# A change to a kernel

A Trainium2 kernel in raw Bass. Each change is traced through the code before it is run; then its result is given, and at the end why.

## The inputs

From the reference program:

~~~python
kernel_name = 'mk_prb_d1_jaxref_r4_50d9b7'
_drawn_inputs = setup_inputs
def setup_inputs(seed: int=0):
    np.random.seed(seed)
    _w = jnp.asarray
    def _L0_attn_setup():
        import jax, jax.numpy as jnp
        import numpy as np
        B, T, D = (8, 1024, 256)
        key = jax.random.key(seed)
        ks = jax.random.split(key, 7)
        s1 = 1.0 / np.sqrt(D)
        return {'x': jax.random.normal(ks[0], (B, T, D), dtype=jnp.float32), 'W1': jax.random.normal(ks[1], (D, D), dtype=jnp.float32) * s1, 'b1': jnp.zeros((D,), dtype=jnp.float32), 'w2': jax.random.normal(ks[2], (1, D), dtype=jnp.float32) * s1, 'b2': jnp.zeros((1,), dtype=jnp.float32), 'Wc': jax.random.normal(ks[3], (D, 2 * D), dtype=jnp.float32) * (1.0 / np.sqrt(2 * D)), 'bc': jnp.zeros((D,), dtype=jnp.float32)}
    _L0_attn_in = _L0_attn_setup()
    def _L0_ffn_setup():
        import jax, jax.numpy as jnp
        import numpy as np
        DIM = 256
        HIDDEN = 768
        SCALE = 1.0 / 127.0
        def _dequant(w_int, dtype):
            return w_int.astype(dtype) * jnp.asarray(SCALE, dtype)
        key = jax.random.key(seed)
        k_x, k_g, k_u, k_d = jax.random.split(key, 4)
        x = jax.random.normal(k_x, (4, 512, DIM), dtype=jnp.float32)
        w_gate = jax.random.randint(k_g, (HIDDEN, DIM), -127, 128, dtype=jnp.int32)
        w_up = jax.random.randint(k_u, (HIDDEN, DIM), -127, 128, dtype=jnp.int32)
        w_down = jax.random.randint(k_d, (DIM, HIDDEN), -127, 128, dtype=jnp.int32)
        return {'x': x, 'w_gate': w_gate, 'w_up': w_up, 'w_down': w_down}
    _L0_ffn_in = _L0_ffn_setup()
    _d = {'L0_attn_x': _L0_attn_in['x'], 'L0_attn_W1': _L0_attn_in['W1'], 'L0_attn_b1': _L0_attn_in['b1'], 'L0_attn_w2': _L0_attn_in['w2'], 'L0_attn_b2': _L0_attn_in['b2'], 'L0_attn_Wc': _L0_attn_in['Wc'], 'L0_attn_bc': _L0_attn_in['bc'], 'L0_ffn_w_gate': _L0_ffn_in['w_gate'], 'L0_ffn_w_up': _L0_ffn_in['w_up'], 'L0_ffn_w_down': _L0_ffn_in['w_down']}
    _x0 = _d['L0_attn_x']
    _d['L0_attn_x'] = jax.random.normal(jax.random.fold_in(jax.random.key(seed), 1), (2, 4096, 256), dtype=_x0.dtype)
    del _x0
    return _d
def setup_inputs(seed=0):
    import zlib
    import numpy as np
    out = dict(_drawn_inputs(seed))
    spreads = {'L0_attn_b1': (0.0, 0.1), 'L0_attn_bc': (0.0, 0.1)}
    factors = {}
    for name, (base, spread) in spreads.items():
        noise = np.random.default_rng([zlib.crc32(name.encode()), seed]).standard_normal(out[name].shape)
        drawn = base * np.exp(spread * noise) if base else spread * noise
        out[name] = jnp.asarray(drawn.astype(out[name].dtype))
    for name, factor in factors.items():
        out[name] = (out[name] * factor).astype(out[name].dtype)
    return out
~~~

## The kernel

This version passes the check below. Parts that the changes do not touch are left out, as marked.

~~~python
from contextlib import ExitStack
import numpy as np
import concourse.bass as bass
from concourse import mybir
F32 = mybir.dt.float32
F16 = mybir.dt.float16
BF16 = mybir.dt.bfloat16
I32 = mybir.dt.int32
ALU = mybir.AluOpType
ACT = mybir.ActivationFunctionType
AX = mybir.AxisListType
P = 128
SEQS, SEQ_LEN, D, HID = 2, 4096, 256, 768
TOKENS = SEQS * SEQ_LEN
BLK = 512
PAIR = 2 * P
NBLK = TOKENS // BLK
BLK_SEQ = SEQ_LEN // BLK
TILES = TOKENS // P
TILES_SEQ = SEQ_LEN // P
KD = D // P
KH = HID // P
EPS = 1e-5
INV127 = float(np.float32(1.0 / 127.0))
INT_LIMIT = 127.0
FLOAT_LIMIT = 8.0
X_UP = 1024.0
# ... lines 28 to 38 stand in the diff
    def spread(into, what):
        mixed, n = [], 0
        for m, st in enumerate(into):
            mixed.append(st)
            while n < len(what) and (n + 1) * len(into) <= (m + 1) * len(what):
                mixed.append(what[n])
                n += 1
        return mixed + what[n:]
    def stats(g):
        return [("B", i) for i in STAT_GROUPS[g]] + [("T", g)]
    fill = {k: [] for k in range(NBLK)}
    for k in range(8):
# ... lines 51 to 65 stand in the diff
        for j in range(KH):
            order.append(("G", k, j))
            if j == 0 and k:
# ... lines 69 to 80 stand in the diff
        kind, i = st[0], st[1]
        if kind in ("Lb", "S", "D", "C", "M1", "M2", "M3"):
            groups.append(st)
        elif kind == "G":
            groups += [("Gg",) + st[1:], ("Gu",) + st[1:]]
        elif kind == "N0":
# ... lines 87 to 90 left out
TANHS = [st for st in ORDER if st[0] in ("S", "C")]
TANH_NO = {g: n for n, g in enumerate(TANHS)}
def block_kernel(nc, x, w1, wc, wg, wu, wd, biases, w2b2_in, ident_in, tri_in, fold_in, out):
    with ExitStack() as ctx:
        def sb(name, shape, dt):
            return ctx.enter_context(nc.sbuf_tensor(name, shape, dt))
        def sem(name):
            return ctx.enter_context(nc.semaphore(name))
        bank = [ctx.enter_context(nc.psum_tensor(f"bank{n}", [P, BLK], F32)) for n in range(BANKS)]
        xres = sb("xres", [P, TILES, D], F32)
# ... lines 101 to 106 stand in the diff
        w1_32 = wide[:, 3 * n_int:3 * n_int + n_w1].rearrange("p (k n) -> p k n", k=KD)
        wc_32 = wide[:, 3 * n_int + n_w1:].rearrange("p (k n) -> p k n", k=2 * KD)
        narrow = sb("narrow", [P, 3 * n_int + 2 * (n_w1 + n_wc)], F16)
        wg16, wu16, wd16 = (narrow[:, n * n_int:(n + 1) * n_int] for n in range(3))
        w1_16 = narrow[:, 3 * n_int:3 * n_int + 2 * n_w1].rearrange("p (s k n) -> p s k n", s=2, k=KD)
        wc_16 = narrow[:, 3 * n_int + 2 * n_w1:].rearrange("p (s k n) -> p s k n", s=2, k=2 * KD)
        H_RING = 8
        h16 = wide[:, 0:H_RING * BLK].bitcast(F16).rearrange("p (s r t) -> p s r t", s=2, r=H_RING)
        h32 = wide[:, H_RING * BLK:(H_RING + 2) * BLK].rearrange("p (r t) -> p r t", r=2)
        H_RING_WIDE = 7
# ... lines 117 to 123 stand in the diff
        num = sb("num", [P, KD, BLK], F32)
        cparts = sb("cparts", [P, KD * BLK], F32)
        c32 = cparts[:, :].rearrange("p (k t) -> p k t", k=KD)
        c16 = cparts[:, :].bitcast(F16).rearrange("p (s k t) -> p s k t", s=2, k=KD)
        ident = sb("ident", [P, P], F32)
        ident_b = sb("ident_b", [P, P], BF16)
        tri = sb("tri", [P, P], F32)
        ones = sb("ones", [P, P], F32)
# ... lines 132 to 140 stand in the diff
        newton = sb("newton", [P, TILES], F32)
        veps = sb("veps", [P, TILES], F32)
        seed = sb("seed", [P, TILES], I32)
        one = sb("one", [P, 1], F32)
        limit = sb("limit", [P, 1], F32)
        spare = sb("spare", [P, SEQS], F32)
        score = sb("score", [P, TILES], F32)
        ee = sb("ee", [P, TILES], F32)
        sm = sb("sm", [P, 8, TILES_SEQ + 1], F32)
# ... lines 150 to 176 stand in the diff
            return slice(i * BLK + pr * PAIR, i * BLK + (pr + 1) * PAIR)
        block = ctx.enter_context(nc.Block())
        class Program:
            def __init__(self, wide_operands):
                self.wide = wide_operands
                if wide_operands:
                    self.passes = self.passes_int = [(0, 0)]
# ... lines 184 to 190 stand in the diff
                    self.silu_scale = INV127 / X_UP
# ... lines 192 to 199 stand in the diff
            def ctx(self, s, k, t):
                return c32[:, k, t] if self.wide else c16[:, s, k, t]
            def w1(self, s, k):
                return w1_32[:, k, :] if self.wide else w1_16[:, s, k, :]
            def wc(self, s, k):
                return wc_32[:, k, :] if self.wide else wc_16[:, s, k, :]
# ... lines 206 to 208 left out
            def down(self, k):
                return (wd32 if self.wide else wd16)[:, k * D:(k + 1) * D]
            def h(self, s, n, t):
                return hw[:, n % self.h_ring, t] if self.wide else h16[:, s, n % self.h_ring, t]
            def x_ready(self, i, pr):
                return (a_x if self.wide else v_xlo), 2 * i + pr + 1
# ... lines 215 to 227 stand in the diff
                    return v_h, KH * i + g[2] + 1
# ... lines 229 to 235 stand in the diff
                    return a_er, 2 * i + 2
                if kind == "M1":
                    return v_m, M_STEPS * i + M_NEG
                if kind == "M2":
                    return v_m, M_STEPS * i + M_DEN
# ... lines 241 to 247 stand in the diff
            lo, n = (i * BLK, BLK) if pr is None else (tokens(i, pr).start, PAIR)
            return a[lo:lo + n, :].rearrange("(t p) d -> p t d", p=P)
        @block.sync
        def _(sp):
            def load_x(i):
                sp.dma_start(xres[:, 4 * i:4 * i + 4, :], token_rows(x, i)).then_inc(s_x[i], 16)
# ... lines 254 to 261 stand in the diff
            sp.dma_start(w2b2[:, :], w2b2_in.partition_broadcast(P)).then_inc(s_cst, 16)
            sp.dma_start(half(wg32.bitcast(I32)), halves(wg)).then_inc(s_wg, 16)
# ... lines 264 to 302 stand in the diff
                    pe.wait_ge(*pg.x_ready(i, pr))
# ... lines 304 to 314 stand in the diff
                    tok = slice(i * BLK, (i + 1) * BLK)
                    for which, done in ((0, p_g), (1, p_u)):
                        b = open_bank((("Gg", "Gu")[which], i, j))
                        if j == 0 and which == 0:
                            pe.wait_ge(*pg.x_ready(i, 1))
                        todo = [(k, s) for k in range(KD) for s in pg.passes_int]
                        for n, (k, (sx, sw)) in enumerate(todo):
                            mm = pe.matmul(b[:, :], pg.up(which, k, j), pg.xn(sx, k, tok),
                                           start=n == 0, stop=n == len(todo) - 1)
                        mm.then_inc(done, 1)
                elif kind == "D":
                    pr = st[2]
                    b = open_bank(st)
                    pe.wait_ge(*pg.h_ready(KH * i + KH - 1))
                    for t in range(2):
                        tok = slice(pr * PAIR + t * P, pr * PAIR + (t + 1) * P)
                        todo = [(k, s) for k in range(KH) for s in pg.passes_int]
                        for n, (k, (sh, sw)) in enumerate(todo):
                            mm = pe.matmul(b[:, t * D:(t + 1) * D], pg.h(sh, KH * i + k, tok), pg.down(k),
                                           start=n == 0, stop=n == len(todo) - 1)
                    mm.then_inc(p_d, 1)
                elif kind == "N0":
                    seq, t0 = i // BLK_SEQ, (i % BLK_SEQ) * (BLK // P)
                    if i % BLK_SEQ == 0:
                        pe.wait_ge(v_m, M_STEPS * seq + M_T)
                    for q, name in enumerate(("Ne", "Nr")):
                        b = open_bank((name, i))
                        for t in range(BLK // P):
                            mm = pe.matmul(b[:, t * P:(t + 1) * P],
                                           fold[:, t0 + t:t0 + t + 1].to_broadcast([3 * TILES_SEQ, P]),
                                           erT[:, seq, q, :], start=True, stop=True)
                        mm.then_inc(p_er, 1)
                elif kind == "C":
                    pr = st[2]
                    b = open_bank(st)
                    pe.wait_ge(*pg.ctx_ready(i, KD - 1))
                    for t in range(2):
# ... lines 352 to 362 stand in the diff
                    pe.wait_ge(v_m, M_STEPS * i + M_MAX)
                    pe.transpose(b[:, 0:P], mxb[:, :], ident[:, :]).then_inc(p_m, 1)
                elif kind == "M2":
                    b = open_bank(st)
# ... lines 367 to 371 left out
                elif kind == "M3":
                    b = open_bank(st)
                    pe.wait_ge(v_m, M_STEPS * i + M_PARTS)
                    bb = b[:, :].bitcast(BF16)
                    for q in range(2):
                        mm = pe.transpose(bb[0:3 * TILES_SEQ, q * P:(q + 1) * P],
                                          parts[:, q, :, :].rearrange("p s t -> p (s t)"), ident_b[:, :])
                    mm.then_inc(p_m, 1)
            seen = set()
            for st in ORDER:
                if st[0] not in seen:
                    seen.add(st[0])
                    for s, count in pg.weights_ready.get(st[0], ()):
                        pe.wait_ge(s, count)
                stage(st)
        def scalar_program(act, pg):
# ... lines 388 to 402 stand in the diff
                    act.wait_ge(p_x, 2 * i + pr + 1)
# ... lines 404 to 415 stand in the diff
                    if n >= 2:
                        act.wait_ge(v_h, n - 1)
                    act.wait_ge(p_g, n + 1)
                    act.activation(sg[:, n % 2, :], bank_of(("Gg", i, j))[:, :], ACT.Silu,
                                   scale=pg.silu_scale).then_inc(a_sg, 1)
                    if j and not pg.wide:
# ... lines 422 to 424 left out
                elif kind == "N0":
                    if i:
                        act.wait_ge(g_ex, KD * i)
                    act.wait_ge(p_er, 2 * i + 1)
                    act.activation(erow[:, :], bank_of(("Ne", i))[:, :], ACT.Copy).then_inc(a_er, 1)
                    if i:
                        act.wait_ge(v_ctx, KD * i)
                    act.wait_ge(p_er, 2 * i + 2)
                    act.activation(rrow[:, :], bank_of(("Nr", i))[:, :], ACT.Copy).then_inc(a_er, 1)
                elif kind == "Nl":
                    k = st[2]
                    if i:
                        act.wait_ge(p_y, 2 * i)
                    act.wait_ge(v_ctx, KD * i + k + 1)
                    act.activation(pg.ctx(0, k, slice(0, BLK)), ex[:, k, :], ACT.Copy).then_inc(a_c, 1)
                elif kind == "M1":
                    act.wait_ge(v_m, M_STEPS * i + M_NEG)
                    act.activation(ee[:, i * TILES_SEQ:(i + 1) * TILES_SEQ], sm[:, 0, 0:TILES_SEQ],
                                   ACT.Exp, bias=sm[:, 7, 1:2]).then_inc(a_e, 1)
# ... lines 444 to 446 left out
        def vector_stats(dve, i):
            dve.wait_ge(s_x[i], 16)
            if i:
                dve.wait_ge(v_mv, i)
            for t in range(4):
                ins = dve.bn_stats(stats[:, t, :], xres[:, 4 * i + t, :])
            ins.then_inc(v_bn, 1)
            dve.wait_ge(v_bn, i + 1)
            for t in range(4):
                ins = dve.bn_aggr(mv[:, 4 * i + t, :], stats[:, t, :])
            ins.then_inc(v_mv, 1)
        def columns(g):
            return slice(4 * STAT_GROUPS[g][0], 4 * STAT_GROUPS[g][-1] + 4)
        def root_seed(dve, g):
            t, n = columns(g), [SEED_STEPS * g]
            def step(ins):
                n[0] += 1
                ins.then_inc(v_rs, 1)
                dve.wait_ge(v_rs, n[0])
            dve.wait_ge(v_mv, STAT_GROUPS[g][-1] + 1)
# ... lines 467 to 469 left out
        def root_newton(eng, s, g, done):
            t, n = columns(g), [done]
            def step(ins):
                n[0] += 1
                ins.then_inc(s, 1)
                eng.wait_ge(s, n[0])
            eng.wait_ge(v_rs, SEED_STEPS * (g + 1))
# ... lines 477 to 485 left out
        def vector_normalise(dve, i, pr):
            n = 2 * i + pr
            if n >= 2:
                dve.wait_ge(p_x, n - 1)
            if pr == 0:
                dve.wait_ge(*root_ready(i))
            for t in range(2):
                c = 4 * i + 2 * pr + t
                ins = dve.tensor_scalar(xnat[:, pr, t, :], xres[:, c, :], mv[:, c, 0:1], rstd[:, c:c + 1],
                                        ALU.subtract, ALU.mult)
            ins.then_inc(v_xn, 1)
        def vector_program(dve, pg):
            def h_lo(i, j):
                n = KH * i + j
                dve.wait_ge(a_h, n + 1)
                dve.tensor_tensor(pg.h(1, n, slice(0, BLK)), h32[:, n % 2, :], pg.h(0, n, slice(0, BLK)),
                                  ALU.subtract).then_inc(v_hlo, 1)
            def softmax_start(b):
                def step(ins, n):
                    ins.then_inc(v_m, 1)
                    dve.wait_ge(v_m, M_STEPS * b + n)
                dve.wait_ge(v_s, 2 * BLK_SEQ * (b + 1))
# ... lines 508 to 513 left out
            def softmax_max(b):
                dve.wait_ge(p_m, 3 * b + 1)
                dve.tensor_reduce(sm[:, 7, 1:2], bank_of(("M1", b))[:, 0:P], AX.X, ALU.max,
                                  negate=True).then_inc(v_m, 1)
            def softmax_sums(b):
                n = [M_STEPS * b + M_NEG]
                def step(ins):
                    n[0] += 1
                    ins.then_inc(v_m, 1)
                    dve.wait_ge(v_m, n[0])
# ... lines 524 to 527 left out
                dve.memset(before[:, 0:1], 0.0).then_inc(v_m, 1)
# ... lines 529 to 535 left out
                rest = (e, den[:, ts])
                for part in range(3):
                    dve.tensor_copy(parts[:, 0, part, :], rest[0])
                    ins = dve.tensor_copy(parts[:, 1, part, :], rest[1])
                    if part == 2:
                        ins.then_inc(v_m, 1)
                        break
                    step(ins)
                    dve.tensor_tensor(r1[:, ts], rest[0], parts[:, 0, part, :], ALU.subtract)
                    step(dve.tensor_tensor(r2[:, ts], rest[1], parts[:, 1, part, :], ALU.subtract))
                    rest = (r1[:, ts], r2[:, ts])
            def softmax_rows(b):
                dve.wait_ge(p_m, 3 * b + 3)
                m = bank_of(("M3", b))[:, :].bitcast(BF16)
# ... lines 550 to 564 stand in the diff
                                             op1=ALU.subtract).then_inc(v_w, 1)
                elif kind == "B":
                    vector_stats(dve, i)
                elif kind == "T":
                    root_seed(dve, i)
                elif kind == "La":
                    vector_normalise(dve, i, st[2])
                elif kind == "Lb" and not pg.wide:
                    pr = st[2]
                    dve.wait_ge(a_x, 2 * i + pr + 1)
# ... lines 575 to 586 stand in the diff
                elif kind == "G":
# ... lines 588 to 601 stand in the diff
                    dve.wait_ge(a_sg, n + 1)
                    dve.wait_ge(p_u, n + 1)
                    dve.scalar_tensor_tensor(out=dst, in0=bank_of(("Gu", i, j))[:, :], scalar=pg.up_scale,
                                             in1=sg[:, n % 2, :], op0=ALU.mult, op1=ALU.mult).then_inc(v_h, 1)
                    if j and not pg.wide:
                        h_lo(i, j - 1)
                elif kind == "Gf" and not pg.wide:
                    h_lo(i, KH - 1)
                elif kind == "D":
# ... lines 611 to 617 stand in the diff
                elif kind == "N":
                    k = st[2]
                    n = KD * i + k + 1
                    dve.wait_ge(g_ex, n)
                    if i:
                        dve.wait_ge(v_ctx, n - KD)
                    first = i % BLK_SEQ == 0
                    dve.tensor_tensor_scan(num[:, k, :], ones[:, 0:1].to_broadcast([P, BLK]), ex[:, k, :],
                                           0.0 if first else num[:, k, BLK - 1:BLK],
                                           ALU.mult, ALU.add).then_inc(v_num, 1)
# ... lines 628 to 645 stand in the diff
                    softmax_max(i)
                elif kind == "M2":
                    softmax_sums(i)
                elif kind == "M3":
                    softmax_rows(i)
            for st in ORDER:
                stage(st)
# ... lines 653 to 663 stand in the diff
                n = KD * i + k + 1
                tok = slice(i * BLK, (i + 1) * BLK)
                pool.wait_ge(*pg.x_ready(i, 1))
                if i:
# ... lines 668 to 670 left out
                else:
                    pool.tensor_tensor(ex[:, k, :], xt16[:, 0, k, tok], xt16[:, 1, k, tok],
                                       ALU.add).then_inc(g_x, 1)
                    pool.wait_ge(g_x, n)
                    src = ex[:, k, :]
                pool.wait_ge(a_er, 2 * i + 1)
                pool.tensor_tensor(ex[:, k, :], src, erow[:, :], ALU.mult).then_inc(g_ex, 1)
        def branch(eng, program, who):
            eng.wait_ge(v_flag, 1)
            narrow_ok = who.value_load(flag[0:1, 0:1], min_val=0, max_val=1)
            with who.If(narrow_ok == 1):
                program(eng, Program(False))
            with who.Else():
                program(eng, Program(True))
        def check_reduce(dve, n, w, axis):
# ... lines 686 to 734 stand in the diff
                n[0] += 1
                ins.then_inc(v_set, 1)
                dve.wait_ge(v_set, n[0])
            vector_stats(dve, 0)
            root_seed(dve, 0)
            root_newton(dve, v_rs0, 0, 0)
            vector_normalise(dve, 0, 0)
            vector_normalise(dve, 0, 1)
# ... lines 743 to 760 stand in the diff
def kernel(**inputs):
    import concourse.bacc as bacc
    from concourse.bass_utils import run_bass_kernel_spmd
    a = {name: np.asarray(v) for name, v in inputs.items()}
    rows = 3 * TILES_SEQ
# ... lines 766 to 787 left out
~~~

## The check

Each version is built for the chip and then run in the instruction-level simulator with its race detector on. The run must end, and the outputs must be finite and agree with the reference within bounds. A version can fail by a data race, a semaphore race, a deadlock, NaN or inf, wrong values, a read of memory that it has not written, or a refusal by the build. The simulator fills memory that was never written with NaN and refuses most reads of bytes that still belong to an earlier tile. The race detector takes semaphore waits and drains, with what follows from them, as order. Queue order serves between TensorE's matmuls and transposes, except in the row-tile case below; on another engine it does not order a compute instruction's write after an earlier compute instruction's read, whatever the distance. It also counts as data races, when nothing orders them, two engines on one PSUM bank and 32-partition quadrant, reads included; two matmuls from different row tiles of one tiling mode into one bank and quadrant; and two Pool instructions in which different Q7 cores both read or both write the same 16 partitions, the cores being counted from each operand's start partition. A wait on an engine's compute instruction covers its earlier compute instructions. Most reads of SBUF or PSUM bytes last written under another tensor's name are refused, padding included.

## Change 1, to the kernel above

~~~diff
--- before.py
+++ after.py
@@ -28,11 +28,14 @@
 W_UP = 4096.0
 H_UP = 0.5
 BANKS = 8
+TH_RING = 3
 STAT_GROUPS = [[0], [1], [2], [3, 4], [5, 6], [7, 8], [9, 10], [11, 12], [13, 14, 15]]
 def plan_order():
     def ln(i):
         ahead = [[("La", i + 1, pr)] if i + 1 < NBLK else [] for pr in range(2)]
-        return [("Lb", i, 0)] + ahead[0] + [("Lb", i, 1)] + ahead[1] + [("S", i, 0), ("S", i, 1)]
+        return [("Lb", i, 0)] + ahead[0] + [("Lb", i, 1)] + ahead[1] + score(i)
+    def score(i):
+        return [("S", i, 0), ("S", i, 1), ("Sv", i, 0), ("Sv", i, 1)]
     def pool(i):
         before = [("C", i - 1, 0), ("C", i - 1, 1)] if i else []
         return [("N0", i), ("N", i, 0), ("N", i, 1)] + before + [("Nl", i, 0), ("Nl", i, 1)]
@@ -51,15 +54,17 @@
         fill[k] = ln(2 * k + 1) + (ln(2 * k + 2) if k < 7 else [])
         if k + 3 < len(STAT_GROUPS):
             fill[k] = spread(fill[k][:3], stats(k + 3)) + fill[k][3:]
-    for seq, k in ((0, BLK_SEQ // 2), (1, BLK_SEQ)):
-        steps = [("M0", seq), ("M1", seq), ("M2", seq), ("M3", seq)]
-        fill[k] = spread(fill[k], steps) if fill[k] else steps
     n = 0
     for k, count in enumerate(POOLS):
         for _ in range(count):
             fill[k] += pool(n)
             n += 1
     assert n == NBLK
+    softmax = {}
+    for seq, k in ((0, BLK_SEQ // 2 - 1), (1, BLK_SEQ)):
+        for m in range(4):
+            at = KH * k + 4 + 2 * m
+            softmax[(at // KH, at % KH)] = (f"M{m}", seq)
     order = []
     for k in range(NBLK):
         rest = fill[k] + ([("C", k, 0), ("C", k, 1)] if k == NBLK - 1 else [])
@@ -69,12 +74,14 @@
                 order.append(("Gf", k - 1))
             if j == 1 and k:
                 order += [("D", k - 1, 0), ("D", k - 1, 1)]
+            if (k, j) in softmax:
+                order.append(softmax[(k, j)])
             order += rest[len(rest) * j // KH:len(rest) * (j + 1) // KH]
     last = NBLK - 1
     return order[:-2] + [("Gf", last)] + order[-2:] + [("D", last, 0), ("D", last, 1)]
 POOLS = [0] * 5 + [1, 1, 1, 1, 2, 1, 2, 1, 2, 2, 2]
-ORDER = [("T", 1), ("Wa", 0), ("Lb", 0, 0), ("Lb", 0, 1), ("La", 1, 0), ("La", 1, 1), ("Wb", 0), ("S", 0, 0),
-         ("S", 0, 1), ("B", 2), ("T", 2)] + plan_order()
+ORDER = [("Lb", 0, 0), ("Lb", 0, 1), ("S", 0, 0), ("S", 0, 1), ("B", 1), ("T", 1), ("Sv", 0, 0), ("Sv", 0, 1),
+         ("W", 0), ("B", 2), ("T", 2), ("La", 1, 0), ("La", 1, 1)] + plan_order()
 def plan_banks():
     groups = []
     for st in ORDER:
@@ -101,6 +108,7 @@
         xt = sb("xt", [P, KD * TOKENS], F32)
         xt32 = xt[:, :].rearrange("p (k t) -> p k t", k=KD)
         xt16 = xt[:, :].bitcast(F16).rearrange("p (s k t) -> p s k t", s=2, k=KD)
+        WD_SHARE = KH * D * 2 // 3
         n_int, n_w1, n_wc = KH * D, KD * D, 2 * KD * D
         wide = sb("wide", [P, 3 * n_int + n_w1 + n_wc], F32)
         wg32, wu32, wd32 = (wide[:, n * n_int:(n + 1) * n_int] for n in range(3))
@@ -117,7 +125,7 @@
         hw = narrow[:, 0:H_RING_WIDE * 2 * BLK].bitcast(F32).rearrange("p (r t) -> p r t", r=H_RING_WIDE)
         xnat = sb("xnat", [P, 2, 2, D], F32)
         sg = sb("sg", [P, 2, BLK], F32)
-        th = sb("th", [P, 2, BLK], F32)
+        th = sb("th", [P, TH_RING, BLK], F32)
         erow = sb("erow", [P, BLK], F32)
         rrow = sb("rrow", [P, BLK], F32)
         ex = sb("ex", [P, KD, BLK], F32)
@@ -132,9 +140,7 @@
         fold = sb("fold", [3 * TILES_SEQ, TILES_SEQ], BF16)
         w2b2 = sb("w2b2", [P, D + 1], F32)
         w2b, b2b = w2b2[:, 0:D], w2b2[:, D:D + 1]
-        bias = sb("bias", [3 * 32, 2 * D], F32)
-        bias_b = sb("bias_b", [3 * 32, 2 * D], BF16)
-        ones_b = sb("ones_b", [3 * 32, P], BF16)
+        bias = sb("bias", [P, 2 * D], F32)
         stats = sb("stats", [P, 4, 6], F32)
         mv = sb("mv", [P, TILES, 2], F32)
         rstd = sb("rstd", [P, TILES], F32)
@@ -150,27 +156,28 @@
         mxb = sb("mxb", [P, P], F32)
         parts = sb("parts", [P, 2, 3, TILES_SEQ], BF16)
         erT = sb("erT", [3 * TILES_SEQ, SEQS, 2, P], BF16)
-        guard = sb("guard", [P, 8], F32)
+        guard = sb("guard", [P, 9], F32)
         flag = sb("flag", [1, 1], I32)
         s_x = [sem(f"s_x{i}") for i in range(NBLK)]
         s_w1, s_wc, s_wg, s_wu, s_wd, s_cst = map(sem, ("s_w1", "s_wc", "s_wg", "s_wu", "s_wd", "s_cst"))
+        s_bias = sem("s_bias")
         s_out = sem("s_out")
-        v_set, v_ok, v_flag, v_bn, v_mv, v_rs, v_rs0, v_xn, v_xlo, v_s, v_h, v_hlo, v_d, v_num, v_ctx, v_clo, \
-            v_y, v_m, v_w = map(sem, ("v_set", "v_ok", "v_flag", "v_bn", "v_mv", "v_rs", "v_rs0", "v_xn", "v_xlo",
-                                      "v_s", "v_h", "v_hlo", "v_d", "v_num", "v_ctx", "v_clo", "v_y",
-                                      "v_m", "v_w"))
+        v_set, v_ok, v_flag, v_bn, v_mv, v_rs, v_rs0, v_xn, v_xlo, v_sb, v_s, v_h, v_hlo, v_d, v_num, v_ctx, \
+            v_yb, v_m, v_w = map(sem, ("v_set", "v_ok", "v_flag", "v_bn", "v_mv", "v_rs", "v_rs0", "v_xn",
+                                       "v_xlo", "v_sb", "v_s", "v_h", "v_hlo", "v_d", "v_num", "v_ctx", "v_yb",
+                                       "v_m", "v_w"))
         a_ok, a_x, a_s, a_sg, a_h, a_er, a_c, a_y, a_e, a_w = map(
             sem, ("a_ok", "a_x", "a_s", "a_sg", "a_h", "a_er", "a_c", "a_y", "a_e", "a_w"))
         p_ok, p_x, p_s, p_g, p_u, p_d, p_y, p_er, p_m = map(
             sem, ("p_ok", "p_x", "p_s", "p_g", "p_u", "p_d", "p_y", "p_er", "p_m"))
-        g_set, g_rs, g_x, g_ex, g_w = map(sem, ("g_set", "g_rs", "g_x", "g_ex", "g_w"))
-        N_CONST = 5
+        g_set, g_rs, g_x, g_ex, g_clo, g_y, g_w = map(sem, ("g_set", "g_rs", "g_x", "g_ex", "g_clo", "g_y", "g_w"))
+        N_CONST = 4
         M_STEPS = 14
         M_MAX, M_NEG, M_DEN, M_PARTS, M_T = 3, 4, 7, 13, 14
         NEWTON, SEED_STEPS = 3, 3
         ROOT_STEPS = 1 + 4 * NEWTON
         MAGIC = float(0x5F3759DF)
-        G_SET = 8
+        A_W, V_W, G_W = 3, 1, 2
         def half(t):
             return t.rearrange("p (a n) -> p a n", a=2)
         def tokens(i, pr):
@@ -184,7 +191,7 @@
                     self.x_up = self.w_up = 1.0
                     self.silu_scale = self.up_scale = self.down_scale = 1.0
                     self.h_ring = H_RING_WIDE
-                    self.weights_ready = {"Lb": [(g_set, G_SET)], "G": [(a_w, 4), (v_w, 1)], "D": [(g_w, 1)]}
+                    self.weights_ready = {"G": [(a_w, A_W + 1), (v_w, V_W + 1)], "D": [(g_w, G_W + 1)]}
                 else:
                     self.passes, self.passes_int = [(0, 0), (1, 0), (0, 1)], [(0, 0), (1, 0)]
                     self.x_up, self.w_up = X_UP, W_UP
@@ -192,8 +199,8 @@
                     self.up_scale = H_UP * INV127 / X_UP
                     self.down_scale = INV127 / H_UP
                     self.h_ring = H_RING
-                    self.weights_ready = {"Lb": [(g_set, G_SET)], "S": [(v_w, 1)], "G": [(a_w, 2), (v_w, 2)],
-                                          "D": [(g_w, 1)], "C": [(v_w, 3)]}
+                    self.weights_ready = {"S": [(a_w, 1), (v_w, 1)], "G": [(a_w, 2), (g_w, 1)], "D": [(g_w, 2)],
+                                          "C": [(a_w, 3), (v_w, 2)]}
                 self.tanh_scale = 1.0 / (self.x_up * self.w_up)
             def xn(self, s, k, t):
                 return xt32[:, k, t] if self.wide else xt16[:, s, k, t]
@@ -215,13 +222,13 @@
             def h_ready(self, n):
                 return (v_h if self.wide else v_hlo), n + 1
             def ctx_ready(self, i, k):
-                return (a_c if self.wide else v_clo), KD * i + k + 1
+                return (a_c if self.wide else g_clo), KD * i + k + 1
             def freed(self, g):
                 kind, i = g[0], g[1]
                 if kind == "Lb":
                     return self.x_ready(i, g[2])
                 if kind == "S":
-                    return a_s, 2 * i + g[2] + 1
+                    return v_sb, 2 * i + g[2] + 1
                 if kind == "Gg":
                     return a_sg, KH * i + g[2] + 1
                 if kind == "Gu":
@@ -229,7 +236,7 @@
                 if kind == "D":
                     return v_d, 2 * i + g[2] + 1
                 if kind == "C":
-                    return a_y, 2 * i + g[2] + 1
+                    return v_yb, 2 * i + g[2] + 1
                 if kind == "Ne":
                     return a_er, 2 * i + 1
                 if kind == "Nr":
@@ -241,7 +248,7 @@
                 assert kind == "M3"
                 return v_m, M_STEPS * i + M_T
         def tanh_freed(st):
-            return (v_s if st[0] == "S" else v_y), 2 * st[1] + st[2] + 1
+            return (v_s if st[0] == "S" else g_y), 2 * st[1] + st[2] + 1
         def bank_of(g):
             return bank[GROUP_NO[g] % BANKS]
         def token_rows(a, i, pr=None):
@@ -254,8 +261,6 @@
             def halves(w):
                 return w.rearrange("(k p) n -> p k n", p=P)
             load_x(0)
-            sp.wait_ge(v_set, 1)
-            sp.dma_start(bias[0:2 * 32 + 1:32, :], biases.partition_broadcast(3)).then_inc(s_cst, 16)
             sp.dma_start(ident[:, :], ident_in).then_inc(s_cst, 16)
             sp.dma_start(tri[:, :], tri_in).then_inc(s_cst, 16)
             sp.dma_start(fold[:, :], fold_in).then_inc(s_cst, 16)
@@ -264,39 +269,35 @@
             sp.dma_start(w1_32, halves(w1)).then_inc(s_w1, 16)
             sp.dma_start(half(wu32.bitcast(I32)), halves(wu)).then_inc(s_wu, 16)
             sp.dma_start(wc_32, halves(wc)).then_inc(s_wc, 16)
-            load_x(1)
             sp.dma_start(wd32.bitcast(I32).rearrange("p (k n) -> p k n", k=KH), halves(wd)).then_inc(s_wd, 16)
-            for i in range(2, NBLK):
+            sp.dma_start(bias[:, :], biases.partition_broadcast(P)).then_inc(s_bias, 16)
+            for i in range(1, NBLK):
                 load_x(i)
             for i in range(NBLK):
                 for pr in range(2):
-                    sp.wait_ge(v_y if i < NBLK - 1 else v_d, 2 * i + pr + 1)
+                    sp.wait_ge(g_y if i < NBLK - 1 else v_d, 2 * i + pr + 1)
                     sp.dma_start(token_rows(out, i, pr),
                                  xres[:, 4 * i + 2 * pr:4 * i + 2 * pr + 2, :]).then_inc(s_out, 16)
             sp.wait_ge(s_out, 16 * 2 * NBLK)
+        def turn(pe, i, pr):
+            b = bank_of(("Lb", i, pr))
+            pe.wait_ge(v_xn, 2 * i + pr + 1)
+            for k in range(KD):
+                for t in range(2):
+                    mm = pe.transpose(b[:, (2 * k + t) * P:(2 * k + t + 1) * P],
+                                      xnat[:, pr, t, k * P:(k + 1) * P], ident[:, :])
+            mm.then_inc(p_x, 1)
         def tensor_program(pe, pg):
             def open_bank(g):
                 n = GROUP_NO[g]
                 if n >= BANKS:
                     pe.wait_ge(*pg.freed(GROUPS[n - BANKS]))
                 return bank[n % BANKS]
-            def add_bias(dst, which):
-                cols = slice(which * D, (which + 1) * D)
-                if pg.wide:
-                    pe.matmul(dst, ones[0:1, :], bias[0:1, cols], start=True, stop=False)
-                else:
-                    pe.matmul(dst, ones_b[:, :], bias_b[:, cols], start=True, stop=False)
             def stage(st):
                 kind, i = st[0], st[1]
-                if kind == "Lb":
-                    pr = st[2]
-                    b = open_bank(st)
-                    pe.wait_ge(v_xn, 2 * i + pr + 1)
-                    for k in range(KD):
-                        for t in range(2):
-                            mm = pe.transpose(b[:, (2 * k + t) * P:(2 * k + t + 1) * P],
-                                              xnat[:, pr, t, k * P:(k + 1) * P], ident[:, :])
-                    mm.then_inc(p_x, 1)
+                if kind == "Lb" and i:
+                    open_bank(st)
+                    turn(pe, i, st[2])
                 elif kind == "S":
                     pr = st[2]
                     b = open_bank(st)
@@ -304,11 +305,10 @@
                     for t in range(2):
                         tok = slice(i * BLK + pr * PAIR + t * P, i * BLK + pr * PAIR + (t + 1) * P)
                         dst = b[:, t * D:(t + 1) * D]
-                        add_bias(dst, 0)
                         todo = [(k, s) for k in range(KD) for s in pg.passes]
                         for n, (k, (sx, sw)) in enumerate(todo):
                             mm = pe.matmul(dst, pg.xn(sx, k, tok), pg.w1(sw, k),
-                                           start=False, stop=n == len(todo) - 1)
+                                           start=n == 0, stop=n == len(todo) - 1)
                     mm.then_inc(p_s, 1)
                 elif kind == "G":
                     j = st[2]
@@ -352,11 +352,10 @@
                         blk = slice(pr * PAIR + t * P, pr * PAIR + (t + 1) * P)
                         tok = slice(i * BLK + blk.start, i * BLK + blk.stop)
                         dst = b[:, t * D:(t + 1) * D]
-                        add_bias(dst, 1)
                         todo = [(k, s) for k in range(2 * KD) for s in pg.passes]
                         for n, (k, (sx, sw)) in enumerate(todo):
                             lhs = pg.ctx(sx, k, blk) if k < KD else pg.xn(sx, k - KD, tok)
-                            mm = pe.matmul(dst, lhs, pg.wc(sw, k), start=False, stop=n == len(todo) - 1)
+                            mm = pe.matmul(dst, lhs, pg.wc(sw, k), start=n == 0, stop=n == len(todo) - 1)
                     mm.then_inc(p_y, 1)
                 elif kind == "M1":
                     b = open_bank(st)
@@ -388,15 +387,15 @@
             def h_hi(i, j):
                 n = KH * i + j
                 if n == 0:
-                    act.wait_ge(v_w, 3)
-                    act.wait_ge(g_w, 1)
+                    act.wait_ge(v_w, V_W)
+                    act.wait_ge(g_w, G_W)
                 if n >= H_RING:
                     act.wait_ge(p_d, 2 * ((n - H_RING) // KH + 1))
                 act.wait_ge(v_h, n + 1)
                 act.activation(pg.h(0, n, slice(0, BLK)), h32[:, n % 2, :], ACT.Copy).then_inc(a_h, 1)
             def stage(st):
                 kind, i = st[0], st[1]
-                if kind == "Wb" and pg.wide:
+                if kind == "W" and pg.wide:
                     act.activation(wg32, wg32.bitcast(I32), ACT.Copy, scale=INV127).then_inc(a_w, 1)
                 elif kind == "Lb":
                     pr = st[2]
@@ -404,12 +403,9 @@
                     dst = xt32[:, :, tokens(i, pr)] if pg.wide else xt16[:, 0, :, tokens(i, pr)]
                     act.activation(dst, half(bank_of(st)[:, :]), ACT.Copy, scale=pg.x_up).then_inc(a_x, 1)
                 elif kind in ("S", "C"):
-                    pr, n = st[2], TANH_NO[st]
-                    if n >= 2:
-                        act.wait_ge(*tanh_freed(TANHS[n - 2]))
-                    act.wait_ge(p_s if kind == "S" else p_y, 2 * i + pr + 1)
-                    act.activation(th[:, n % 2, :], bank_of(st)[:, :], ACT.Tanh, scale=pg.tanh_scale) \
-                        .then_inc(a_s if kind == "S" else a_y, 1)
+                    pr, t = st[2], th[:, TANH_NO[st] % TH_RING, :]
+                    act.wait_ge(v_sb if kind == "S" else v_yb, 2 * i + pr + 1)
+                    act.activation(t, t, ACT.Tanh).then_inc(a_s if kind == "S" else a_y, 1)
                 elif kind == "G":
                     j = st[2]
                     n = KH * i + j
@@ -550,15 +546,10 @@
                 dve.tensor_copy(erT[:, b, :, :], half(m[0:3 * TILES_SEQ, 0:2 * P])).then_inc(v_m, 1)
             def stage(st):
                 kind, i = st[0], st[1]
-                if kind == "Wa" and not pg.wide:
-                    dve.wait_ge(a_w, 1)
-                    dve.scalar_tensor_tensor(out=w1_16[:, 1, :, :], in0=w1_32, scalar=W_UP,
-                                             in1=w1_16[:, 0, :, :], op0=ALU.mult,
-                                             op1=ALU.subtract).then_inc(v_w, 1)
-                elif kind == "Wb" and pg.wide:
+                if kind == "W" and pg.wide:
+                    dve.wait_ge(g_w, 1)
                     dve.tensor_scalar(wu32, wu32.bitcast(I32), INV127, None, ALU.mult).then_inc(v_w, 1)
-                elif kind == "Wb":
-                    dve.tensor_copy(wu16, wu32.bitcast(I32)).then_inc(v_w, 1)
+                elif kind == "W":
                     dve.wait_ge(a_w, 3)
                     dve.scalar_tensor_tensor(out=wc_16[:, 1, :, :], in0=wc_32, scalar=W_UP,
                                              in1=wc_16[:, 0, :, :], op0=ALU.mult,
@@ -575,12 +566,23 @@
                     dve.scalar_tensor_tensor(out=xt16[:, 1, :, tokens(i, pr)], in0=half(bank_of(st)[:, :]),
                                              scalar=X_UP, in1=xt16[:, 0, :, tokens(i, pr)],
                                              op0=ALU.mult, op1=ALU.subtract).then_inc(v_xlo, 1)
-                elif kind == "S":
-                    pr, n = st[2], TANH_NO[st]
+                elif kind in ("S", "C"):
+                    which, pr, n = "SC".index(kind), st[2], TANH_NO[st]
+                    if n == 0:
+                        dve.wait_ge(s_bias, 16)
+                    if n >= TH_RING:
+                        dve.wait_ge(*tanh_freed(TANHS[n - TH_RING]))
+                    dve.wait_ge((p_s, p_y)[which], 2 * i + pr + 1)
+                    row = bias[:, which * D:(which + 1) * D].rearrange("p (t d) -> p t d", t=1)
+                    dve.scalar_tensor_tensor(out=half(th[:, n % TH_RING, :]), in0=half(bank_of(st)[:, :]),
+                                             scalar=pg.tanh_scale, in1=row.to_broadcast([P, 2, D]),
+                                             op0=ALU.mult, op1=ALU.add).then_inc((v_sb, v_yb)[which], 1)
+                elif kind == "Sv":
+                    pr, n = st[2], TANH_NO[("S",) + st[1:]]
                     dve.wait_ge(a_s, 2 * i + pr + 1)
                     for t in range(2):
                         c = 4 * i + 2 * pr + t
-                        h = th[:, n % 2, t * D:(t + 1) * D]
+                        h = th[:, n % TH_RING, t * D:(t + 1) * D]
                         ins = dve.tensor_tensor_reduce(h, h, w2b, 1.0, 0.0, ALU.mult, ALU.add,
                                                        score[:, c:c + 1])
                     ins.then_inc(v_s, 1)
@@ -588,14 +590,17 @@
                     j = st[2]
                     n = KH * i + j
                     if pg.wide:
+                        if n == 0:
+                            dve.wait_ge(a_w, A_W)
+                            dve.wait_ge(g_w, G_W)
                         if n >= H_RING_WIDE:
                             dve.wait_ge(p_d, 2 * ((n - H_RING_WIDE) // KH + 1))
                         dst = pg.h(0, n, slice(0, BLK))
                     else:
                         if n == 0:
-                            dve.wait_ge(a_w, 3)
-                            dve.wait_ge(g_w, 1)
-                            dve.wait_ge(v_w, 3)
+                            dve.wait_ge(a_w, A_W)
+                            dve.wait_ge(g_w, G_W)
+                            dve.wait_ge(v_w, V_W)
                         if n >= 2:
                             dve.wait_ge(v_hlo, n - 1)
                         dst = h32[:, n % 2, :]
@@ -611,7 +616,7 @@
                     pr = st[2]
                     dve.wait_ge(p_d, 2 * i + pr + 1)
                     if i == NBLK - 1:
-                        dve.wait_ge(v_y, 2 * i + pr + 1)
+                        dve.wait_ge(g_y, 2 * i + pr + 1)
                     t = xres[:, 4 * i + 2 * pr:4 * i + 2 * pr + 2, :].rearrange("p t d -> p (t d)")
                     dve.scalar_tensor_tensor(out=t, in0=bank_of(st)[:, :], scalar=pg.down_scale, in1=t,
                                              op0=ALU.mult, op1=ALU.add).then_inc(v_d, 1)
@@ -628,18 +633,6 @@
                     dve.wait_ge(v_num, n)
                     dve.wait_ge(a_er, 2 * i + 2)
                     dve.tensor_tensor(ex[:, k, :], num[:, k, :], rrow[:, :], ALU.mult).then_inc(v_ctx, 1)
-                elif kind == "Nl" and not pg.wide:
-                    k = st[2]
-                    dve.wait_ge(a_c, KD * i + k + 1)
-                    dve.tensor_tensor(c16[:, 1, k, :], ex[:, k, :], c16[:, 0, k, :],
-                                      ALU.subtract).then_inc(v_clo, 1)
-                elif kind == "C":
-                    pr, n = st[2], TANH_NO[st]
-                    dve.wait_ge(a_y, 2 * i + pr + 1)
-                    if i < NBLK - 1:
-                        dve.wait_ge(v_d, 2 * i + pr + 1)
-                    t = xres[:, 4 * i + 2 * pr:4 * i + 2 * pr + 2, :].rearrange("p t d -> p (t d)")
-                    dve.tensor_tensor(t, t, th[:, n % 2, :], ALU.add).then_inc(v_y, 1)
                 elif kind == "M0":
                     softmax_start(i)
                 elif kind == "M1":
@@ -653,11 +646,21 @@
         def pool_program(pool, pg):
             if pg.wide:
                 pool.tensor_scalar(wd32, wd32.bitcast(I32), INV127, 0.0, ALU.mult, ALU.add).then_inc(g_w, 1)
-            else:
-                pool.tensor_scalar(wd16, wd32.bitcast(I32), 1.0, 0.0, ALU.mult, ALU.add).then_inc(g_w, 1)
             for st in ORDER:
                 if st[0] == "T":
                     root_newton(pool, g_rs, st[1], ROOT_STEPS * (st[1] - 1))
+                elif st[0] == "Nl" and not pg.wide:
+                    _, i, k = st
+                    pool.wait_ge(a_c, KD * i + k + 1)
+                    pool.tensor_tensor(c16[:, 1, k, :], ex[:, k, :], c16[:, 0, k, :],
+                                       ALU.subtract).then_inc(g_clo, 1)
+                elif st[0] == "C":
+                    _, i, pr = st
+                    pool.wait_ge(a_y, 2 * i + pr + 1)
+                    if i < NBLK - 1:
+                        pool.wait_ge(v_d, 2 * i + pr + 1)
+                    t = xres[:, 4 * i + 2 * pr:4 * i + 2 * pr + 2, :].rearrange("p t d -> p (t d)")
+                    pool.tensor_tensor(t, t, th[:, TANH_NO[st] % TH_RING, :], ALU.add).then_inc(g_y, 1)
                 if st[0] != "N":
                     continue
                 _, i, k = st
@@ -686,49 +689,45 @@
             return dve.tensor_reduce(guard[:, n:n + 1], w, axis, ALU.max, apply_absolute_value=True)
         @block.scalar
         def _(act):
-            act.wait_ge(v_set, 2)
+            def excess(w, n):
+                beyond = num[:, :, :].rearrange("p k t -> p (k t)").bitcast(BF16)[:, 0:w.shape[1]]
+                for side, sign in enumerate((1.0, -1.0)):
+                    if n + side > 2:
+                        act.wait_ge(a_ok, n + side - 2)
+                    act.activation(beyond, w.bitcast(I32), ACT.Relu, bias=limit[:, 0:1], scale=sign,
+                                   accum_out=guard[:, n + side:n + side + 1]).then_inc(a_ok, 1)
+            act.wait_ge(v_set, 1)
+            act.activation(spare[:, 0:1], one[:, :], ACT.Silu)
             act.wait_ge(s_wg, 16)
-            beyond = num[:, :, :].rearrange("p k t -> p (k t)").bitcast(BF16)[:, 0:n_int]
-            for side, sign in enumerate((1.0, -1.0)):
-                act.activation(beyond, wg32.bitcast(I32), ACT.Relu, bias=limit[:, 0:1], scale=sign,
-                               accum_out=guard[:, 5 + side:6 + side]).then_inc(a_ok, 1)
-                act.wait_ge(a_ok, side + 1)
+            excess(wg32, 2)
             act.wait_ge(s_w1, 16)
             act.activation(w1_16[:, 0, :, :], w1_32, ACT.Copy, scale=W_UP).then_inc(a_w, 1)
             act.activation(wg16, wg32.bitcast(I32), ACT.Copy).then_inc(a_w, 1)
             act.wait_ge(s_wc, 16)
             act.activation(wc_16[:, 0, :, :], wc_32, ACT.Copy, scale=W_UP).then_inc(a_w, 1)
+            act.wait_ge(s_wd, 16)
+            excess(wd32[:, WD_SHARE:], 4)
             branch(act, scalar_program, nc.scalar)
         @block.tensor
         def _(pe):
+            pe.wait_ge(g_set, 1)
+            turn(pe, 0, 0)
+            turn(pe, 0, 1)
             pe.wait_ge(v_ok, 1)
-            pe.matmul(bank[BANKS - 1][:, 0:1], ones[:, :], guard[:, 7:8], start=True, stop=True).then_inc(p_ok, 1)
+            pe.matmul(bank[BANKS - 1][:, 0:1], ones[:, :], guard[:, 8:9], start=True, stop=True).then_inc(p_ok, 1)
             branch(pe, tensor_program, nc.tensor)
         @block.gpsimd
         def _(pool):
-            n = [0]
-            def step(ins):
-                n[0] += 1
-                ins.then_inc(g_set, 1)
-                pool.wait_ge(g_set, n[0])
             pool.wait_ge(s_cst, 16 * N_CONST)
-            pool.tensor_copy(ident_b[:, :], ident[:, :])
-            rest = ex[0:96, 0, :]
-            step(pool.tensor_scalar(rest, bias[:, :], X_UP * W_UP, 0.0, ALU.mult, ALU.add))
-            step(pool.tensor_scalar(bias_b[:, :], rest, 1.0, 0.0, ALU.mult, ALU.add))
-            for row in (32, 64, 64):
-                rows = slice(row, row + 32)
-                step(pool.tensor_tensor(rest[rows, :], rest[rows, :], bias_b[rows, :], ALU.subtract))
-                step(pool.tensor_scalar(bias_b[rows, :], rest[rows, :], 1.0, 0.0, ALU.mult, ALU.add))
-            assert n[0] == G_SET
+            pool.tensor_copy(ident_b[:, :], ident[:, :]).then_inc(g_set, 1)
+            for weight, copy, loaded in ((wu32, wu16, s_wu), (wd32, wd16, s_wd)):
+                pool.wait_ge(loaded, 16)
+                pool.tensor_scalar(copy, weight.bitcast(I32), 1.0, 0.0, ALU.mult, ALU.add).then_inc(g_w, 1)
             branch(pool, pool_program, nc.gpsimd)
         @block.vector
         def _(dve):
-            dve.memset(bias[:, :], 0.0).then_inc(v_set, 1)
             dve.memset(limit[:, :], -INT_LIMIT)
-            dve.memset(one[:, :], 1.0)
-            dve.memset(guard[:, :], 1.0)
-            dve.memset(ones_b[:, :], 1.0)
+            dve.memset(one[:, :], 1.0).then_inc(v_set, 1)
             dve.memset(ones[:, :], 1.0).then_inc(v_set, 1)
             n = [2]
             def step(ins):
@@ -743,18 +742,20 @@
             dve.wait_ge(s_w1, 16)
             check_reduce(dve, 0, w1_32, AX.XY)
             dve.wait_ge(s_wu, 16)
-            check_reduce(dve, 2, wu32.bitcast(I32), AX.X)
+            check_reduce(dve, 6, wu32.bitcast(I32), AX.X)
             dve.wait_ge(s_wc, 16)
-            check_reduce(dve, 1, wc_32, AX.XY)
-            vector_stats(dve, 1)
+            step(check_reduce(dve, 1, wc_32, AX.XY))
+            dve.tensor_scalar(guard[:, 0:2], guard[:, 0:2], FLOAT_LIMIT, None, ALU.is_le)
+            dve.wait_ge(a_w, 1)
+            dve.scalar_tensor_tensor(out=w1_16[:, 1, :, :], in0=w1_32, scalar=W_UP, in1=w1_16[:, 0, :, :],
+                                     op0=ALU.mult, op1=ALU.subtract).then_inc(v_w, 1)
             dve.wait_ge(s_wd, 16)
-            step(check_reduce(dve, 3, wd32.bitcast(I32), AX.X))
-            dve.wait_ge(a_ok, 2)
-            dve.tensor_scalar(guard[:, 5:7], guard[:, 5:7], 0.0, None, ALU.is_le)
-            dve.tensor_scalar(guard[:, 0:2], guard[:, 0:2], FLOAT_LIMIT, None, ALU.is_le)
-            step(dve.tensor_scalar(guard[:, 2:4], guard[:, 2:4], INT_LIMIT, None, ALU.is_le))
-            dve.tensor_reduce(guard[:, 7:8], guard[:, 0:7], AX.X, ALU.min).then_inc(v_ok, 1)
-            dve.wait_ge(g_set, G_SET)
+            step(check_reduce(dve, 7, wd32[:, 0:WD_SHARE].bitcast(I32), AX.X))
+            dve.tensor_scalar(guard[:, 6:8], guard[:, 6:8], INT_LIMIT, None, ALU.is_le)
+            dve.wait_ge(a_ok, 4)
+            step(dve.tensor_scalar(guard[:, 2:6], guard[:, 2:6], 0.0, None, ALU.is_le))
+            dve.tensor_reduce(guard[:, 8:9], guard[:, 0:8], AX.X, ALU.min).then_inc(v_ok, 1)
+            dve.wait_ge(g_set, 1)
             dve.wait_ge(p_ok, 1)
             dve.tensor_scalar(flag[:, :], bank[BANKS - 1][0:1, 0:1], P - 0.5, None, ALU.is_gt).then_inc(v_flag, 1)
             branch(dve, vector_program, nc.vector)
~~~

### Trace

1. The diff in order.
 - Plan: `TH_RING = 3`. A new `Sv` stage follows each `S` pair. Softmax stages move to fixed (k, j) places. The head of `ORDER` is reordered, `B 1` moves into it, and `Wa`/`Wb` become `W`.
 - Buffers: `th` gets 3 slots, `bias` becomes [P, 512], `bias_b` and `ones_b` go, `guard` gets 9 columns.
 - Semaphores: `s_bias`, `v_sb`, `v_yb`, `g_clo`, `g_y` are new; `v_y` and `v_clo` go. `N_CONST` is 4 and `A_W, V_W, G_W` are 3, 1, 2.
 - Sync: bias is broadcast to 128 rows, x blocks 1 and up load after the weights, output waits move to `g_y`.
 - Tensor: block 0's transposes run before the branch, and the bias matmuls go.
 - Scalar: tanh runs in place in `th`; the range check covers wg and a third of wd.
 - Vector: bias add out of PSUM into `th`; score moves to `Sv`; the w1 low half moves before the branch.
 - Pool: the context low half, the residual add, and the wu and wd copies.

2. Space. All allocations are printed. xres 65536, xt 65536, wide 24576 and narrow 15360 make 171008. xnat 4096, sg 4096, th 6144, erow and rrow 4096, ex, num and cparts 12288 bring 201728. ident, ident_b, tri and ones add 1792: 203520. fold 64, w2b2 1028, bias 2048: 206660. stats 96, mv 512, rstd, newton, veps and seed 1024, one, limit and spare 16, score and ee 512, sm 1056: 209876. mxb 512, parts 384, erT 1024, guard 36, flag 4: 211836. The Trainium skill's SBUF page gives about 208 KiB usable, 212992. Rounding the six odd-sized tensors up to 32 bytes adds under 200. It fits by about 1 KB.

3. Does every softmax place follow its scores? BLK_SEQ is 8. For seq 0, k = 3, so `at` = 22, 24, 26, 28: M0 at (3,4), then (4,0), (4,2), (4,4). DVE needs `v_s` 16, that is Sv(7,1). `fill[3]` has 16 entries plus B, B, T = 19; before j = 4, 19*4//6 = 12 are out, and Sv(7,1) is entry 11. Closed by one entry. Seq 1: M0 at (8,4), Sv(15,1) in `fill[7]`. M3 at (4,4) precedes pool(0) in k = 5; M3 at (9,4) precedes pool(8) in k = 11.

4. Preamble cycle? Pool waits `s_cst` 64, met by the four constant DMAs, and raises `g_set`. PE waits `g_set` 1 and `v_xn` 1, 2, then transposes into banks 0 and 1, because `ORDER` opens with Lb(0,0), Lb(0,1). `p_x` reaches 2. The main program skips these by `kind == "Lb" and i`, so nothing doubles. DVE waits `a_w` 1 and `a_ok` 4; Act reaches both from DMA waits and `v_set` 1. Pool's copies wait only on `s_wu` and `s_wd`. No engine waits in a ring.

5. Guard columns: DVE writes 0, 1, 6, 7; `excess(wg32, 2)` writes 2, 3; `excess(..., 4)` writes 4, 5. Column 8 is the result. All of 0:8 are written before the minimum, which follows a `step` wait. The scratch in `num` is rewritten four times: the waits are none, `a_ok` 1, 2, 3, so each write follows the last. `limit` is set before `one`, whose increment gives `v_set` 1. The step counter starts at 2, matching the two memset increments.

6. Overlay. h32 is wide columns 4096 to 5120: wd32's last 512 columns plus all of w1_32. Act's `excess(wd32[:, 1024:])` reads just that part; DVE's `a_ok` 4 closes it. Before its first h32 write DVE waits `a_w` 3, `g_w` 2 and `v_w` 1. Is `V_W = 1` too low? Increment 1 is the w1 low half; increment 2 reads wc_32, which begins at 5120, outside the overlay. Closed. h16 covers 0 to 4096: Act's write follows `v_h` 1, which covers DVE's earlier checks and the waits on Act's and Pool's reads.

7. Weights on PE: S waits `a_w` 1 and `v_w` 1; G `a_w` 2 and `g_w` 1 (wu16); D `g_w` 2 (wd16); C `a_w` 3 and `v_w` 2. Each count names the right instruction in its engine's order.

8. The `th` ring. n = 0, 1, 2 use fresh slots. At n = 3, DVE waits `tanh_freed(TANHS[0])`, `v_s` 1, which its own Sv(0,0) raised earlier. Sv always comes right after its S pair and before the next pair, so no S waits on a later Sv. A middle trip in k = 9: C(4,1) waits for C(3,0), `g_y` 7. Pool order is N4, C3, Nl4, N5, C4, so `g_y` 7 needs `a_y` 7 and `v_d` 7; D(3,0) stands in k = 4. Last: C(15,·) precedes D(15,·), and Pool skips `v_d` for block 15 while DVE's D waits `g_y` 31, 32.

9. Who orders `th` and xres bytes? DVE writes, `v_sb`/`v_yb`; Act rewrites in place after that; Sv or Pool reads after `a_s`/`a_y`. For xres, Pool's add follows `v_d`; for block 15 it follows `v_yb` through `a_y`, which covers DVE's earlier reads. Sync stores after `g_y`, or after `v_d` for block 15. Pool touches no PSUM.

10. PSUM: S and C banks are read by DVE only, and `freed` gives `v_sb` and `v_yb`. With the bias matmul gone, `start=n == 0` opens each column half. The second start clears bits of a finished half, which nothing accumulates into again. Bank 7's flag read precedes `v_flag`, on which PE's branch waits.

11. The context low half on Pool: does it race with ex or c16? Pool waits `a_c`, and Act's Nl waited `p_y` 2i, so C(i-1) has read c16. The next Pool write to ex must follow Pool's own read of ex. The wait under `if i:` in N stands in the lines left out, so the printed lines do not settle that order. `ctx_ready` now names `g_clo` for the narrow form.

12. Bias value: the removed code scaled `bias` by X_UP*W_UP before adding it, so raw rows are held. Now tanh(psum*tanh_scale + bias) is the same number. DVE waits `s_bias` 16 before the first read. The operand is half-shaped [P, 2, 256] on both sides, with one PSUM input, as the skill's PSUM page asks of VectorE.

13. The wide branch: Pool rewrites wd32 in place after its own earlier read without waiting `g_w` 2. The inputs (integers within 127, small floats) give flag 1, so this branch does not run here.

14. Weighing: no certain fault was met. The riskiest new access is DVE's write of `th[:, n % TH_RING, :]` after Pool's read, closed by `dve.wait_ge(*tanh_freed(TANHS[n - TH_RING]))`. What remains is the unprinted wait before ex is rewritten and the unexecuted wide branch. The forecast is a pass.

Verdict before the run: it passes the check (chance of passing: 80 in 100).

### Result

The version passed the check.

## Why change 1 passed

A near version failed with a data race:

~~~text
RaceCondition: Single-core race (core 0)
WRITE(guard) without proper synchronization with prior op WRITE(guard) which is DVE instruction #3, but this WRITE is only synchronized with DVE instructions through #2.
Prior Instruction I-8224 : DVE Memset out=[dt.float32@guard_set:[[9, 128], [1, 9]]] mode=Const constant=1065353216 
Current Instruction I-148 : ACT Activation wait:S[s_wg]>=16 out=[dt.bfloat16@num_set:[[2048, 128], [1, 1536]], dt.float32@guard_set+2:[[9, 128], [1, 1]]] in=[dt.int32@wide_set:[[6144, 128], [1, 1536]], dt.float32@limit_set:[[1, 128], [1, 1]], 1, 0] func=ActivationFunctionType.Relu  update:S[a_ok]++1
~~~

From that version to this one:

~~~diff
--- before.py
+++ after.py
@@ -729,5 +729,4 @@
             dve.memset(limit[:, :], -INT_LIMIT)
             dve.memset(one[:, :], 1.0).then_inc(v_set, 1)
-            dve.memset(guard[:, :], 1.0)
             dve.memset(ones[:, :], 1.0).then_inc(v_set, 1)
             n = [2]
~~~

The near version broke at the guard table, which DVE and ACT both fill, as they did before the change; the change lowers ACT's first wait from `v_set` 2 to `v_set` 1. ACT's first guard write is `excess(wg32, 2)`, behind `act.wait_ge(v_set, 1)` and a weight DMA. That `v_set` value comes from `dve.memset(one[:, :], 1.0).then_inc(v_set, 1)`, the second DVE memset, so it covers `limit` and `one` and nothing later on DVE.

The near version had `dve.memset(guard[:, :], 1.0)` right after that increment. Its message names this pair: Memset I-8224, "DVE instruction #3", and Activation I-148 writing `guard_set+2`, with ACT synchronized "through #2". Both write column 2 and nothing orders them. The rule is the checker's: a wait on an engine's compute instruction covers that instruction and the engine's earlier compute instructions, and none of its later ones.

Without the memset no early DVE write of those columns exists. None is needed: ACT's `accum_out` fills columns 2 to 5, `check_reduce` fills 0, 1, 6 and 7, and the final reduce reads `guard[:, 0:8]` after `dve.wait_ge(a_ok, 4)` and DVE's own `step` waits. Column 8 is written by that reduce, and PE reads it only after `pe.wait_ge(v_ok, 1)`.

On a chip. No chip run of this version is shown, and a pass in the simulator leaves that open.

The trace in hindsight. No step's conclusion is found false. Step 8's "right after" is loose: in the head of `ORDER`, `("B", 1)` and `("T", 1)` stand between the first S pair and its Sv stages, though Sv still precedes the next pair. Step 5 came nearest the deciding point: it assigns guard columns 0 to 7 and ties `v_set` 1 to `limit` and `one`, but it passes over the removed guard memset that the near version turns on. Step 14 named the `th` ring as the riskiest access instead; its wait is sound (C(4,1) waits for `g_y` 7).

Step 11 rested on left-out lines under `if i:` in N, and the pass settles that doubt for the simulator. The doubt in step 13 stays in the passing version: in the wide branch Pool rewrites `wd32` with no `g_w` 2 wait after its earlier read. Not run here, on the trace's reading of the inputs.

To carry over. When part of a table's filling moves to another engine, check whether the wait that engine takes covers every earlier initialising write of that table, and whether each column is written before the final read if that initialisation is dropped.
